# A change to a kernel

A Trainium2 kernel in raw Bass. Each change is traced through the code before it is run; then its result is given, and at the end why.

## The inputs

From the reference program:

~~~python
kernel_name = 'mk_metaformer_d2_conv_nchw256_7f2a2e'
~~~

The reference program's inputs, by name, type and shape:

~~~text
x: float32 [2, 256, 48, 48]
L0_conv_w_qkv: float32 [768, 256]
L0_conv_w_lepe: float32 [256, 1, 3, 3]
L0_conv_b_lepe: float32 [256]
L0_conv_w_proj: float32 [256, 256]
L0_conv_b_proj: float32 [256]
L0_ffn_Wr: float32 [256, 8]
L0_ffn_br: float32 [8]
L0_ffn_ln_g: float32 [8, 256]
L0_ffn_ln_b: float32 [8, 256]
L0_ffn_W1: float32 [8, 256, 1024]
L0_ffn_b1: float32 [8, 1024]
L0_ffn_W2: float32 [8, 1024, 256]
L0_ffn_b2: float32 [8, 256]
L1_conv_Wq: float32 [256, 256]
L1_conv_Wk: float32 [256, 256]
L1_conv_Wv: float32 [256, 256]
L1_conv_Wout: float32 [256, 768]
L1_conv_bout: float32 [256]
L1_ffn_router_w: float32 [8, 256]
L1_ffn_w1: float32 [8, 256, 256]
L1_ffn_b1: float32 [8, 256]
L1_ffn_w2: float32 [8, 256, 256]
L1_ffn_b2: float32 [8, 256]
~~~

## The kernel

This version passes the check below. Parts that the changes do not touch are left out, as marked.

~~~python
from contextlib import ExitStack
import concourse.bass as bass
from concourse import mybir
F32 = mybir.dt.float32
F16 = mybir.dt.float16
ALU = mybir.AluOpType
ACT = mybir.ActivationFunctionType
AX = mybir.AxisListType
ds = bass.ds
P = 128
B, C, HW = 2, 256, 48
N = HW * HW
T = B * N
CT = C // P
HEADS, HD = 8, 32
CH = 8 * HW
NCH = T // CH
QC = N // CH
KT = N // P
TT = T // P
SUB = CH // P
PAIRS = B * HEADS // 2
SCALE = float(HD) ** -0.5
E = 8
# ... lines 25 to 28 left out
        self.nc, self.keep, self.n, self.phase = nc, keep, 0, []
    def sem(self, name):
        self.n += 1
        self.phase.append(self.nc.alloc_semaphore(name=f"{name}_{self.n}"))
        return self.phase[-1]
    def block(self):
        with self.nc.Block() as block:
            @block.sync
            def _(sp):
                for sem in self.phase:
                    sp.sem_inc(sem, 1)
        return self.nc.Block()
    def end_phase(self):
        with self.nc.Block() as block:
            @block.sync
            def _(sp):
                for sem in self.phase:
                    sp.sem_clear(sem)
        for sem in self.phase:
            self.nc.release_semaphore(sem)
        self.phase.clear()
    def sb(self, ctx, name, shape, dt=F32):
        self.n += 1
        return ctx.enter_context(self.nc.sbuf_tensor(f"{name}_{self.n}", shape, dt))
    def ps(self, ctx, name, shape, dt=F32):
# ... lines 54 to 57 left out
def split_matmul(pe, out, w_hi, w_lo, x_hi, x_lo, first, last):
    pe.matmul(out, w_hi, x_hi, start=first, stop=False)
    pe.matmul(out, w_hi, x_lo, start=False, stop=False)
    return pe.matmul(out, w_lo, x_hi, start=False, stop=last)
def layer_norm(core, src, hi, lo, ones, eps_tile, keep32=None, add_back=False, one=None):
# ... lines 63 to 73 left out
        block = ctx.enter_context(core.block())
# ... lines 75 to 111 left out
        def _(act):
            with act.Fori(0, NCH // 2) as i:
                for b in range(2):
                    act.wait_ge(centred_ready, 2 * i + b + 2)
                    act.wait_ge(var_ready, 2 * i + 1)
                    act.activation(square[:, b], centred[:, b], ACT.Square).then_inc(square_ready, 1)
                for b in range(2):
                    act.wait_ge(var_ready, 2 * i + b + 2)
                    act.wait_ge(rstd_ready, 2 * i + 1)
                    act.activation(std[:, b], var_ps[:, b, 0:CH], ACT.Sqrt, bias=eps_tile[:, 0:1]).then_inc(std_ready, 1)
                for b in range(2):
                    act.wait_ge(norm_ready, 2 * i + b + 2)
                    act.activation(hi[:, :, ds((2 * i + b) * CH, CH)], centred[:, b], ACT.Copy).then_inc(hi_ready, 1)
        @block.gpsimd
        def _(pool):
            with pool.Fori(0, NCH // 2) as i:
                for b in range(2):
                    chunk = ds((2 * i + b) * CH, CH)
                    if keep32 is not None:
                        pool.wait_ge(norm_ready, 2 * i + b + 2)
                        copy(pool, keep32[:, :, chunk], centred[:, b], one).then_inc(back_ready, 1)
                    if add_back:
                        pool.wait_ge(norm_ready, 2 * i + b + 2)
                        pool.tensor_tensor(src[:, :, chunk], src[:, :, chunk], centred[:, b],
                                           ALU.add).then_inc(back_ready, 1)
                    pool.wait_ge(hi_ready, 2 * i + b + 2)
                    pool.tensor_tensor(lo[:, :, chunk], centred[:, b], hi[:, :, chunk],
                                       ALU.subtract).then_inc(lo_ready, 1)
def split_weights(core, pairs):
    nc = core.nc
    with ExitStack() as ctx:
        stages = [core.sb(ctx, "stage", list(src.shape)) for src, _, _ in pairs]
        loaded = [core.sem("loaded") for _ in pairs]
        hi_ready, lo_ready = core.sem("w_hi_ready"), core.sem("w_lo_ready")
        block = ctx.enter_context(core.block())
        @block.sync
        def _(sp):
            for (src, _, _), stage, ready in zip(pairs, stages, loaded):
                sp.dma_start(stage[:], src).then_inc(ready, 16)
        @block.scalar
        def _(act):
            for (_, hi, _), stage, ready in zip(pairs, stages, loaded):
                act.wait_ge(ready, 16 + 1)
                act.activation(hi, stage[:], ACT.Copy).then_inc(hi_ready, 1)
        @block.vector
        def _(dve):
            for n, ((_, hi, lo), stage) in enumerate(zip(pairs, stages)):
                dve.wait_ge(hi_ready, n + 2)
                dve.tensor_tensor(lo, stage[:], hi, ALU.subtract).then_inc(lo_ready, 1)
def project(core, xh, xl, wqk, wv, qk_dram, v_dram, v_cm, sigmoid, k_tok=None):
# ... lines 162 to 187 left out
        block = ctx.enter_context(core.block())
# ... lines 189 to 289 left out
        def _(pool):
            if k_tok is not None:
                with pool.Fori(0, NCH // 2) as i:
                    for b in range(2):
                        c = 2 * i + b
                        pool.wait_ge(kt_hi, c + 2)
                        pool.tensor_tensor(k_tok[1][:, ds(c * SUB, SUB), :], k_gate[:, b],
                                           k_tok[0][:, ds(c * SUB, SUB), :], ALU.subtract).then_inc(kt_lo, 1)
# ... lines 298 to 321 left out
def softmax_attention(core, qk_dram, v_dram, v_cm, w_tap, b_tap, out_cm, ident, den_ones_dram, den_spread_dram):
    nc = core.nc
    with ExitStack() as ctx:
# ... lines 325 to 334 left out
        rden = core.sb(ctx, "rden", [P, CH])
# ... lines 336 to 350 left out
        block = ctx.enter_context(core.block())
# ... lines 352 to 388 left out
        def _(pe):
# ... lines 390 to 396 left out
            def max_products(banks, b, h, tile, third):
                for j in range(2):
                    mm = pe.matmul(banks[:, j, 0:CH], qs[b][0:3 * HD, h, ds(tile * P, P)],
# ... lines 400 to 402 left out
            def values(g, qc, b, kt):
# ... lines 404 to 412 left out
                for h in range(2):
                    mm = pe.matmul(acc_ps[low + h * HD:low + (h + 1) * HD, 0:CH], den_ones[:, qc],
                                   prob[:, kt % 3, h], start=qc == 0 and kt == 0, stop=qc == QC - 1 and kt == KT - 1)
                mm.then_inc(valued, 1)
            def spread(g, k, b, qc):
# ... lines 418 to 482 left out
        def _(act):
# ... lines 484 to 497 left out
            def pair_steps(g, b, last):
                chunk = (2 * g + b) * QC
# ... lines 500 to 636 left out
def window_norms(core, qk_dram, k_tok, masks, mask_dram, head_sum_dram, rden):
# ... lines 638 to 640 left out
    ROWS = len(WINDOWS) * HEADS
    W = len(WINDOWS)
    with ExitStack() as ctx:
        head_sum = core.sb(ctx, "head_sum", [P, W * CT, ROWS])
# ... lines 645 to 650 left out
        const_in, cleared, boxed, multiplied, summed, guarded, inverted, q_whole = (
            core.sem(n) for n in ("const_in", "cleared", "boxed", "multiplied", "summed", "guarded", "inverted", "q_whole"))
        q_in = [core.sem("q_in") for _ in range(2)]
        block = ctx.enter_context(core.block())
        @block.sync
        def _(sp):
            sp.dma_start(masks[:], mask_dram).then_inc(const_in, 16)
            sp.dma_start(head_sum[:], head_sum_dram).then_inc(const_in, 16)
            with sp.Fori(0, NCH) as c:
                for m in range(CT):
                    sp.wait_ge(q_whole, CT * c + 1)
                    for half in range(2):
                        sp.dma_start(q_half[:, m, half], qk_dram[half, m * P:(m + 1) * P, ds(c * CH, CH)]).then_inc(q_in[m], 16)
        @block.tensor
        def _(pe):
# ... lines 666 to 671 left out
            for image in range(B):
                for qc in range(QC):
                    c = image * QC + qc
                    for m in range(CT):
                        for w in range(W):
                            pe.wait_ge(multiplied, CT * W * c + 1)
                            steps = [s for s in window_steps(qc) if w in s[2]]
                            for n, (kt, key, _) in enumerate(steps):
                                r0, r1 = parts[w][key] if n else (0, CH // HW)
                                cols = slice(r0 * HW, r1 * HW)
                                for half in range(2):
                                    mm = pe.matmul(box_ps[:, m * W + w, cols],
# ... lines 684 to 692 left out
        def _(pool):
            pool.memset(rden[:], 0.0).then_inc(cleared, 1)
# ... lines 695 to 713 left out
def window_attention(core, qk_dram, v_dram, masks, o_dram):
    nc = core.nc
    W = len(WINDOWS)
# ... lines 717 to 720 left out
    S, M = len(plan), len(items)
# ... lines 722 to 731 left out
    mine = {who: [m for m in range(M) if on_pool[m] == who] for who in (False, True)}
    with ExitStack() as ctx:
# ... lines 734 to 745 left out
        loaded = [core.sem("loaded") for _ in range(2)]
        block = ctx.enter_context(core.block())
# ... lines 748 to 752 left out
        def _(sp):
            def load(g, b):
                tok = ds(g % B * N, N)
                for h in range(2):
                    row = (g // B * 4 + 2 * b + h) * HD
                    for dst, first, order in ((qs[b], 0, (0, 0, 1)), (ks[b], C, (0, 1, 0))):
                        for part, half in enumerate(order):
                            sp.dma_start(dst[part * HD:(part + 1) * HD, h, :],
                                         qk_dram[half, ds(first + row, HD), tok]).then_inc(loaded[b], 16)
                sp.dma_start(vs[b][:], v_dram[tok, ds((g // B * 4 + 2 * b) * HD, 2 * HD)].rearrange(
                    "(t p) c -> p t c", p=P)).then_inc(loaded[b], 16)
# ... lines 764 to 780 left out
        def _(pe):
            def scores(pair, n, b):
                qc, kt, _, _ = plan[n]
                pe.wait_ge(copied, pair * S + (n - 1 if n >= 2 else 0) + 1)
                for h in range(2):
                    mm = pe.matmul(s_ps[n % 2][:, h, 0:CH], ks[b][:, h, kt * P:(kt + 1) * P],
                                   qs[b][:, h, qc * CH:(qc + 1) * CH], start=True, stop=True)
                mm.then_inc(scored, 1)
            def values(pair, b):
                scores(pair, 0, b)
                scores(pair, 1, b)
                for m, (n, w) in enumerate(items):
# ... lines 793 to 799 left out
                    pe.wait_ge(masked[who], pair * len(mine[who]) + index + 2)
                    for h in range(2):
                        mm = pe.matmul(acc_ps[lane(w) + h * HD:lane(w) + (h + 1) * HD, w, cols],
                                       vs[b][:, kt, h * HD:(h + 1) * HD],
                                       kept[who][:, index % RING, h, cols], start=first_of[m], stop=last_of[m])
                    mm.then_inc(valued, 1)
            with pe.Fori(0, PAIRS // 2) as g:
                for b in range(2):
                    pe.wait_ge(loaded[b], 13 * 16 * (g + 1) + 1)
                    values(2 * g + b, b)
        @block.scalar
        def _(act):
            with act.Fori(0, PAIRS) as pair:
                def take(qc):
                    for w in range(W):
# ... lines 815 to 817 left out
                        lanes = slice(lane(w), lane(w) + 2 * HD)
                        act.activation(result[lanes, w], acc_ps[lanes, w, 0:CH], ACT.Copy).then_inc(taken, 1)
                for n, (qc, _, _, _) in enumerate(plan):
# ... lines 821 to 823 left out
                    for who, sem in ((False, masked_dve), (True, masked_pool)):
                        act.wait_ge(sem, pair * len(mine[who]) + (done_by(who, n - 3) if n >= 3 else 0) + 1)
                    act.activation(whole[:, n % 3], s_ps[n % 2][:, :, 0:CH], ACT.Copy).then_inc(copied, 1)
                take(QC - 1)
        def mask_items(engine, who, sem):
            with engine.Fori(0, PAIRS) as pair:
                for index, m in enumerate(mine[who]):
                    n, w = items[m]
                    engine.wait_ge(copied, pair * S + n + 2)
                    before = mine[who][index - RING] + 1 if index >= RING else 0
                    engine.wait_ge(valued, pair * M + before + 1)
                    cols = slice(rows[m][0] * HW, rows[m][1] * HW)
                    mask = masks[:, slots[w, plan[n][2]], cols].unsqueeze(1).broadcast_to(
                        [P, 2, (rows[m][1] - rows[m][0]) * HW])
                    engine.tensor_tensor(kept[who][:, index % RING, :, cols], whole[:, n % 3, :, cols], mask,
                                         ALU.mult).then_inc(sem, 1)
        @block.vector
        def _(dve):
            mask_items(dve, False, masked_dve)
# ... lines 843 to 860 stand in the diff
                        sp.wait_ge(made, 4 * i + 1)
                        sp.dma_start(stage[:, b], o_dram[:, ds((2 * i + b) * CH, CH)].rearrange(
# ... lines 863 to 868 stand in the diff
                    if scaled_too:
                        for k in range(tiles):
                            pe.wait_ge(scaled, (2 * i + b) * tiles + k - 1) if b or k >= 3 else \
                                pe.wait_ge(scaled, 2 * i * tiles + 1)
                            pe.matmul(r_ps[:, k % 3, 0:CH], spread[:, k], rden[:, chunk],
                                      start=True, stop=True).then_inc(spreaded, 1)
                        pe.wait_ge(scaled, (2 * i + b + 1) * tiles + 1)
                    for m in range(CT):
                        pe.wait_ge(added, 4 * i + 1)
                        for k in range(tiles):
                            src = stage[:, b, k] if scaled_too else o_cm[:, k, chunk]
                            mm = pe.matmul(y_ps[:, 2 * b + m, 0:CH], weight[:, k, m * P:(m + 1) * P], src,
                                           start=k == 0, stop=k == tiles - 1)
                        mm.then_inc(made, 1)
        @block.vector
        def _(dve):
            with dve.Fori(0, NCH // 2) as i:
                for b in range(2):
                    if scaled_too:
                        dve.wait_ge(fetched[b], 16 * (i + 1) + 1)
                        for k in range(tiles):
                            dve.wait_ge(spreaded, (2 * i + b) * tiles + k + 2)
                            dve.tensor_tensor(stage[:, b, k], stage[:, b, k], r_ps[:, k % 3, 0:CH],
                                              ALU.mult).then_inc(scaled, 1)
                    for m in range(CT):
                        dve.wait_ge(made, 4 * i + 2 * b + m + 2)
                        x = x_cm[:, m, ds((2 * i + b) * CH, CH)]
                        dve.scalar_tensor_tensor(out=x, in0=y_ps[:, 2 * b + m, 0:CH], scalar=bias[:, m:m + 1], in1=x,
                                                 op0=ALU.add, op1=ALU.add).then_inc(added, 1)
def route(core, th, tl, wr, br, comb, iota):
    nc = core.nc
    wr_hi, wr_lo = wr
    with ExitStack() as ctx:
        big = [P, TT, E]
        small = [P, TT]
# ... lines 904 to 906 left out
        made, step, exped = core.sem("made"), core.sem("step"), core.sem("exped")
        block = ctx.enter_context(core.block())
# ... lines 909 to 911 left out
        def _(pe):
            with pe.Fori(0, TT) as t:
                out = l_ps[:, ds(t * E, E)]
                tok = ds(t * P, P)
                for k in range(CT):
                    pe.matmul(out, th[:, k, tok], wr_hi[:, k, :], start=k == 0, stop=False)
                    pe.matmul(out, tl[:, k, tok], wr_hi[:, k, :], start=False, stop=False)
                    mm = pe.matmul(out, th[:, k, tok], wr_lo[:, k, :], start=False, stop=k == CT - 1)
                mm.then_inc(made, 1)
        @block.scalar
        def _(act):
            act.wait_ge(step, 3 + 1)
            act.activation(prob[:], work[:], ACT.Exp).then_inc(exped, 1)
        @block.vector
        def _(dve):
            count = 0
            def then(ins):
                nonlocal count
                count += 1
                ins.then_inc(step, 1)
                dve.wait_ge(step, count + 1)
            dve.wait_ge(made, TT + 1)
# ... lines 934 to 936 left out
            else:
                then(dve.tensor_tensor(logits[:], scores, br.unsqueeze(1).broadcast_to(big), ALU.add))
            then(dve.tensor_reduce(top[:], logits[:], AX.X, ALU.max))
            then(dve.tensor_tensor(work[:], logits[:], wide(top), ALU.subtract))
            dve.wait_ge(exped, 1 + 1)
            then(dve.tensor_reduce(total[:], prob[:], AX.X, ALU.add))
            then(dve.reciprocal(total[:], total[:]))
            then(dve.tensor_tensor(prob[:], prob[:], wide(total), ALU.mult))
            for hot in (hot1, hot2):
                then(dve.tensor_tensor(work[:], logits[:], wide(top), ALU.is_lt))
                then(dve.scalar_tensor_tensor(out=work[:], in0=work[:], scalar=float(E), in1=experts,
                                              op0=ALU.mult, op1=ALU.add))
                then(dve.tensor_reduce(index[:], work[:], AX.X, ALU.min))
                then(dve.tensor_tensor(hot[:], experts, wide(index), ALU.is_equal))
                if hot is hot1:
                    then(dve.scalar_tensor_tensor(out=logits[:], in0=hot[:], scalar=-3.0e38, in1=logits[:],
                                                  op0=ALU.mult, op1=ALU.add))
                    then(dve.tensor_reduce(top[:], logits[:], AX.X, ALU.max))
            then(dve.tensor_tensor(hot1[:], hot1[:], hot2[:], ALU.add))
            then(dve.tensor_tensor(prob[:], prob[:], hot1[:], ALU.mult))
            then(dve.tensor_reduce(total[:], prob[:], AX.X, ALU.add))
            then(dve.tensor_scalar(total[:], total[:], 1e-12, None, ALU.max))
            then(dve.reciprocal(rest[:], total[:]))
            then(dve.tensor_tensor(comb[:], prob[:], wide(rest), ALU.mult))
def experts(core, x_cm, xh, xl, comb, w1, b1, w2, b2, hidden, ident, one, ln_g=None, ln_b=None):
# ... lines 962 to 967 stand in the diff
        acc = core.sb(outer, "acc", [P, TT, C])
        with ExitStack() as ctx:
            w1_in = core.sb(ctx, "w1_in", [P, CT, hidden])
            w2_in = core.sb(ctx, "w2_in", [P, MT, C])
            w1s = [[core.sb(ctx, "w1s", [P, CT, hidden], F16) for _ in range(2)] for _ in range(2)]
            w2s = [[core.sb(ctx, "w2s", [P, MT, C], F16) for _ in range(2)] for _ in range(2)]
            b1_all = core.sb(ctx, "b1_all", [P, E, MT])
            bias1 = core.sb(ctx, "bias1", [P, 2, MT])
            h32 = core.sb(ctx, "h32", [P, 2, CH])
            hh = core.sb(ctx, "hh", [P, 2, MT, CH], F16)
            hl = core.sb(ctx, "hl", [P, 2, MT, CH], F16)
            g_all = core.sb(ctx, "g_all", [P, E, CT])
            b_all = core.sb(ctx, "b_all", [P, E, CT])
            h_ps = core.ps(ctx, "h_ps", [P, HR, 512])
            y_ps = core.ps(ctx, "y_ps", [P, 3, 512])
            bias_ps = core.ps(ctx, "bias_ps", [P, 512])
# ... lines 984 to 991 stand in the diff
            def _(sp):
                sp.dma_start(b1_all[:], b1).then_inc(small_in, 16)
                if norm:
                    sp.dma_start(g_all[:], ln_g).then_inc(small_in, 16)
                    sp.dma_start(b_all[:], ln_b).then_inc(small_in, 16)
                for e in range(E):
                    sp.wait_ge(split, 4 * e + 1)
                    sp.wait_ge(bias_ready, e + 1)
                    sp.dma_start(w1_in[:], w1_v[e]).then_inc(w_in, 16)
                    sp.dma_start(w2_in[:], w2_v[e]).then_inc(w_in, 16)
            @block.gpsimd
            def _(pool):
                pool.wait_ge(small_in, (48 if norm else 16) + 1)
                def prepare(i, b):
# ... lines 1006 to 1012 stand in the diff
                            pool.tensor_tensor(w1_in[:, k], w1_in[:, k], g_all[:, ds(e, 1), k].broadcast_to([P, hidden]),
                                               ALU.mult).then_inc(scaled, 1)
                        pool.wait_ge(scaled, 2 * (e + 1) + 1)
                    copy(pool, w1s[b][0][:], w1_in[:], one).then_inc(split, 1)
                    copy(pool, w2s[b][0][:], w2_in[:], one).then_inc(split, 1)
                    pool.wait_ge(split, 4 * e + 2 + 1)
                    pool.tensor_tensor(w1s[b][1][:], w1_in[:], w1s[b][0][:], ALU.subtract).then_inc(split, 1)
                    pool.tensor_tensor(w2s[b][1][:], w2_in[:], w2s[b][0][:], ALU.subtract).then_inc(split, 1)
                prepare(0, 0)
                prepare(0, 1)
                with pool.Fori(1, E // 2) as i:
# ... lines 1024 to 1026 left out
            def _(pe):
                if norm:
                    pe.wait_ge(small_in, 48 + 1)
                def bias_products(e):
                    pe.wait_ge(w_in, 32 * (e + 1) + 1)
                    pe.wait_ge(bias_ready, e + 1)
                    for m in range(MT):
                        for k in range(CT):
                            mm = pe.matmul(bias_ps[:, m:m + 1], w1_in[:, k, m * P:(m + 1) * P],
                                           b_all[:, ds(e, 1), k], start=k == 0, stop=k == CT - 1)
# ... lines 1037 to 1075 stand in the diff
            @block.scalar
            def _(act):
                act.wait_ge(small_in, (48 if norm else 16) + 1)
                with act.Fori(0, E // 2) as i:
                    for b in range(2):
                        e = 2 * i + b
                        act.wait_ge(bias_ready, e + 2)
                        with act.Fori(0, NCH // 2) as j:
                            for s in range(2):
                                c = e * NCH + 2 * j + s
                                for m in range(MT):
                                    act.wait_ge(h_made, c * MT + m + 2)
                                    act.wait_ge(h_split, c * MT + m - 1 + 1) if (s or m >= 2) else \
                                        act.wait_ge(h_split, 2 * MT * (e * (NCH // 2) + j) + 1)
                                    bank = h_ps[:, m % HR, 0:CH] if MT >= HR else h_ps[:, s * MT + m, 0:CH]
# ... lines 1091 to 1097 stand in the diff
            def _(dve):
                dve.memset(acc[:], 0.0).then_inc(zeroed, 1)
                dve.wait_ge(zeroed, 1 + 1)
                dve.wait_ge(small_in, (48 if norm else 16) + 1)
                def bias(e, half):
                    b1_one = b1_all[:, ds(e, 1), :].rearrange("p e m -> p (e m)")
                    if norm:
                        dve.wait_ge(bias_made, e + 2)
# ... lines 1106 to 1136 stand in the diff
                expert_steps(E // 2 - 1, False)
        core.end_phase()
        add_tokens(core, x_cm, acc, ident, comb, b2)
        core.end_phase()
def add_tokens(core, x_cm, acc, ident, comb, b2):
    nc = core.nc
    with ExitStack() as ctx:
        stage = core.sb(ctx, "stage", [P, 2, SUB, C])
        weights = core.sb(ctx, "weights", [P, 2, SUB, P])
        turned_weights = core.sb(ctx, "turned_weights", [P, 2, CH])
        b2_rows = core.sb(ctx, "b2_rows", [P, C])
# ... lines 1148 to 1151 left out
        staged, turned, added = core.sem("staged"), core.sem("turned"), core.sem("added")
        block = ctx.enter_context(core.block())
        @block.sync
        def _(sp):
            sp.wait_ge(cleared, 2 + 1)
            sp.dma_start(b2_rows[0:E, :], b2).then_inc(b2_in, 16)
        @block.scalar
        def _(act):
            with act.Fori(0, NCH // 2) as i:
                for b in range(2):
                    act.wait_ge(turned, 2 * i + 1)
                    act.activation(stage[:, b], acc[:, ds((2 * i + b) * SUB, SUB), :], ACT.Copy).then_inc(staged, 1)
                for b in range(2):
                    act.wait_ge(w_turned, 2 * i + b + 2)
                    act.wait_ge(turned, 2 * i + 1)
                    act.activation(turned_weights[:, b], w_ps[:, b, 0:CH], ACT.Copy).then_inc(w_ready, 1)
        @block.gpsimd
        def _(pool):
            pool.memset(weights[:], 0.0).then_inc(cleared, 1)
            pool.memset(b2_rows[:], 0.0).then_inc(cleared, 1)
        @block.tensor
        def _(pe):
            pe.wait_ge(b2_in, 16 + 1)
            with pe.Fori(0, NCH // 2) as i:
                for b in range(2):
                    pe.wait_ge(weighed, 2 * i + b + 2)
                    pe.wait_ge(w_ready, 2 * i + 1)
                    for t in range(SUB):
                        mm = pe.transpose(w_ps[:, b, t * P:(t + 1) * P], weights[:, b, t], ident[:])
                    mm.then_inc(w_turned, 1)
                for b in range(2):
                    pe.wait_ge(staged, 2 * i + b + 2)
                    pe.wait_ge(w_ready, 2 * i + b + 2)
                    pe.wait_ge(added, 2 * i + 1)
                    for k in range(CT):
                        pe.matmul(t_ps[:, b, k, 0:CH], b2_rows[:, k * P:(k + 1) * P], turned_weights[:, b],
                                  start=True, stop=False)
                        for t in range(SUB):
                            mm = pe.matmul(t_ps[:, b, k, t * P:(t + 1) * P], stage[:, b, t, k * P:(k + 1) * P], ident[:],
                                           start=False, stop=t == SUB - 1)
                    mm.then_inc(turned, 1)
        @block.vector
        def _(dve):
            dve.wait_ge(cleared, 2 + 1)
            with dve.Fori(0, NCH // 2) as i:
                for b in range(2):
                    dve.wait_ge(w_turned, 2 * i + 1)
                    dve.tensor_copy(weights[:, b, :, 0:E], comb[:, ds((2 * i + b) * SUB, SUB), :]).then_inc(weighed, 1)
                for b in range(2):
                    dve.wait_ge(turned, 2 * i + b + 2)
                    x = x_cm[:, :, ds((2 * i + b) * CH, CH)]
                    dve.tensor_tensor(x, t_ps[:, b, :, 0:CH], x, ALU.add).then_inc(added, 1)
def metaformer(nc, ins, out):
    with ExitStack() as keep:
        core = Core(nc, keep)
        qk_dram = nc.dram_tensor("qk_scratch", [2, 2 * C, T], F16, kind="Internal").ap()
        v_dram = nc.dram_tensor("v_scratch", [T, C], F32, kind="Internal").ap()
        o_dram = nc.dram_tensor("o_scratch", [3, C, T], F32, kind="Internal").ap()
        x_cm = core.sb(keep, "x_cm", [P, CT, T])
        ones = core.sb(keep, "ones", [P, P])
        ones32 = core.sb(keep, "ones32", [P, HD])
        ident = core.sb(keep, "ident", [P, P])
        iota = core.sb(keep, "iota", [P, E])
        eps5, eps6 = core.sb(keep, "eps5", [P, 1]), core.sb(keep, "eps6", [P, 1])
        small = {}
# ... lines 1217 to 1222 stand in the diff
            def _(sp):
                for b in range(B):
                    for k in range(CT):
                        sp.dma_start(x_cm[:, k, b * N:(b + 1) * N], ins["x"][b, k * P:(k + 1) * P, :]).then_inc(loaded, 16)
                for name, src in (("b_proj", "L0_conv_b_proj"), ("b_out", "L1_conv_bout"), ("b_tap", "L0_conv_b_lepe")):
# ... lines 1228 to 1234 stand in the diff
                pool.memset(ones32[:], 1.0).then_inc(const_set, 1)
                pool.memset(eps5[:], 1e-5).then_inc(const_set, 1)
                pool.memset(eps6[:], 1e-6).then_inc(const_set, 1)
                pool.memset(ident[:], 0.0).then_inc(ident_zero, 1)
                pool.wait_ge(ident_zero, 1 + 1)
                pool.affine_select(out=ident[:], in_=ident[:], compare_op=ALU.not_equal, fill=1.0, base=0,
                                   pattern=[[-1, P]], channel_multiplier=1).then_inc(const_set, 1)
                pool.iota(iota[:], pattern=[[1, E]], base=0, channel_multiplier=0,
                          allow_small_or_imprecise_dtypes=True).then_inc(const_set, 1)
        core.end_phase()
        with ExitStack() as ctx:
            v_cm = core.sb(ctx, "v_cm", [P, CT, T])
            with ExitStack() as proj:
# ... lines 1248 to 1254 stand in the diff
                project(core, xh, xl, wqk, wv, qk_dram, v_dram, v_cm, sigmoid=False)
                core.end_phase()
            out_cm = core.sb(ctx, "out_cm", [P, CT * T])
# ... lines 1258 to 1322 stand in the diff
        stored = core.sem("stored")
        with core.block() as block:
            @block.sync
            def _(sp):
                for b in range(B):
# ... lines 1328 to 1340 stand in the diff
        for delta, sub in window_parts(w):
            key = sub * P + np.arange(P)
            query = np.arange(CH)
            dy = (key // HW)[:, None] + 8 * delta - (query // HW)[None, :]
            dx = (key % HW)[:, None] - (query % HW)[None, :]
            seen = (dy >= -(w // 2)) & (dy < w // 2) & (dx >= -(w // 2)) & (dx < w // 2)
            tiles.append(seen.astype(np.float16))
    return np.ascontiguousarray(np.stack(tiles, 1))
def kernel(**inputs):
# ... lines 1350 to 1360 left out
    head_sum = np.zeros((P, 3 * CT, 3 * HEADS), np.float32)
    for k in range(3 * CT):
        for p in range(P):
            head_sum[p, k, (k * P + p) // HD] = 1.0
    head_spread = np.zeros((P, 3 * CT, P), np.float32)
# ... lines 1366 to 1378 left out
        "w_qk0": by_tile(q0, k0), "w_v0": tiled(v0),
        "w_proj": tiled(a["L0_conv_w_proj"].T), "L0_conv_b_proj": by_channel(a["L0_conv_b_proj"]),
        "L0_conv_w_lepe": tiled(a["L0_conv_w_lepe"].reshape(C, 9)), "L0_conv_b_lepe": by_channel(a["L0_conv_b_lepe"]),
        "w_r0": tiled(a["L0_ffn_Wr"]), "L0_ffn_br": a["L0_ffn_br"].reshape(1, E),
        "w_qk1": by_tile(a["L1_conv_Wq"].T, a["L1_conv_Wk"].T), "w_v1": tiled(a["L1_conv_Wv"].T),
        "w_out": tiled(a["L1_conv_Wout"].T), "L1_conv_bout": by_channel(a["L1_conv_bout"]),
        "w_r1": tiled(a["L1_ffn_router_w"].T),
# ... lines 1386 to 1393 left out
    ins = {k: nc.dram_tensor(f"in_{k}", v.shape, mybir.dt.from_np(v.dtype), kind="ExternalInput").ap()
# ... lines 1395 to 1399 left out
~~~

## The check

Each version is built for the chip and then run in the instruction-level simulator with its race detector on. The run must end, and the outputs must be finite and agree with the reference within bounds. A version can fail by a data race, a semaphore race, a deadlock, NaN or inf, wrong values, a read of memory that it has not written, or a refusal by the build. The simulator fills memory that was never written with NaN and refuses most reads of bytes that still belong to an earlier tile.

## Change 1, to the kernel above

~~~diff
--- before.py
+++ after.py
@@ -843,18 +843,21 @@
         @block.gpsimd
         def _(pool):
             mask_items(pool, True, masked_pool)
-def project_out(core, x_cm, weight, bias, tiles, o_cm=None, o_dram=None, rden=None, spread=None):
+def project_out(core, x_cm, weight, bias, tiles, o_cm=None, o_dram=None, rden=None, spread=None, fetch=()):
     nc = core.nc
     scaled_too = o_dram is not None
     with ExitStack() as ctx:
         stage = core.sb(ctx, "stage", [P, 2, tiles, CH]) if scaled_too else None
         y_ps = core.ps(ctx, "y_ps", [P, 4, 512])
         r_ps = core.ps(ctx, "r_ps", [P, 3, 512])
-        made, added, spreaded, scaled = (core.sem(n) for n in ("made", "added", "spreaded", "scaled"))
+        made, added, spreaded, scaled, const_in = (
+            core.sem(n) for n in ("made", "added", "spreaded", "scaled", "const_in"))
         fetched = [core.sem("fetched") for _ in range(2)]
         block = ctx.enter_context(core.block())
         @block.sync
         def _(sp):
+            for dst, src in fetch:
+                sp.dma_start(dst[:], src).then_inc(const_in, 16)
             if scaled_too:
                 with sp.Fori(0, NCH // 2) as i:
                     for b in range(2):
@@ -863,6 +866,8 @@
                             "(k p) t -> p k t", p=P)).then_inc(fetched[b], 16)
         @block.tensor
         def _(pe):
+            if fetch:
+                pe.wait_ge(const_in, 16 * len(fetch) + 1)
             with pe.Fori(0, NCH // 2) as i:
                 for b in range(2):
                     chunk = ds((2 * i + b) * CH, CH)
@@ -962,6 +967,7 @@
     nc = core.nc
     MT = hidden // P
     HR = 4
+    FIRST = NCH // 4 if ln_g is not None else NCH // 2
     w1_v = w1.rearrange("e (k p) h -> e p k h", p=P)
     w2_v = w2.rearrange("e (k p) c -> e p k c", p=P)
     with ExitStack() as outer:
@@ -984,8 +990,9 @@
             small_in, w_in = core.sem("small_in"), core.sem("w_in")
             zeroed = core.sem("zeroed")
             scaled, split, bias_made, bias_ready = (core.sem(n) for n in ("scaled", "split", "bias_made", "bias_ready"))
-            h_made, h_ready, h_hi, h_split, y_made, y_taken = (
-                core.sem(n) for n in ("h_made", "h_ready", "h_hi", "h_split", "y_made", "y_taken"))
+            h_made, h_ready, h_hi, h_split, y_taken = (
+                core.sem(n) for n in ("h_made", "h_ready", "h_hi", "h_split", "y_taken"))
+            y_made = [core.sem("y_made") for _ in range(2)]
             block = ctx.enter_context(core.block())
             norm = ln_g is not None
             @block.sync
@@ -1006,7 +1013,8 @@
                     e = 2 * i + b
                     pool.wait_ge(w_in, 32 * (e + 1) + 1)
                     if not isinstance(i, int):
-                        pool.wait_ge(y_made, TT * (2 * i - 1 + b) + 1)
+                        for made in y_made:
+                            pool.wait_ge(made, TT // 2 * (2 * i - 1 + b) + 1)
                     if norm:
                         pool.wait_ge(bias_made, e + 2)
                         for k in range(CT):
@@ -1037,39 +1045,48 @@
                     mm.then_inc(bias_made, 1)
                 if norm:
                     bias_products(0)
+                def hidden_products(b, e, j, s):
+                    c = e * NCH + 2 * j + s
+                    chunk = ds((2 * j + s) * CH, CH)
+                    for m in range(MT):
+                        pe.wait_ge(h_ready, 2 * MT * (e * (NCH // 2) + j) + 1) if s * MT + m < HR else \
+                            pe.wait_ge(h_ready, c * MT + m + 2 - HR)
+                        for k in range(CT):
+                            mm = split_matmul(pe, h_ps[:, m % HR, 0:CH] if MT >= HR else h_ps[:, s * MT + m, 0:CH],
+                                              w1s[b][0][:, k, m * P:(m + 1) * P], w1s[b][1][:, k, m * P:(m + 1) * P],
+                                              xh[:, k, chunk], xl[:, k, chunk], k == 0, k == CT - 1)
+                        mm.then_inc(h_made, 1)
+                def output_products(b, e, j, s):
+                    c = e * NCH + 2 * j + s
+                    pe.wait_ge(h_split, (c + 1) * MT + 1)
+                    for t in range(SUB):
+                        pe.wait_ge(y_taken, c * SUB + 1)
+                        tok = slice(t * P, (t + 1) * P)
+                        for m in range(MT):
+                            pe.matmul(y_ps[:, t, 0:C], hh[:, s, m, tok], w2s[b][0][:, m, :], start=m == 0, stop=False)
+                            pe.matmul(y_ps[:, t, 0:C], hl[:, s, m, tok], w2s[b][0][:, m, :], start=False, stop=False)
+                            mm = pe.matmul(y_ps[:, t, 0:C], hh[:, s, m, tok], w2s[b][1][:, m, :],
+                                           start=False, stop=m == MT - 1)
+                        mm.then_inc(y_made[s], 1)
+                def part_of_chunks(b, e, j0, j1):
+                    hidden_products(b, e, j0, 0)
+                    with pe.Fori(j0, j1 - 1) as j:
+                        hidden_products(b, e, j, 1)
+                        output_products(b, e, j, 0)
+                        hidden_products(b, e, j + 1, 0)
+                        output_products(b, e, j, 1)
+                    hidden_products(b, e, j1 - 1, 1)
+                    output_products(b, e, j1 - 1, 0)
+                    output_products(b, e, j1 - 1, 1)
                 def expert_steps(i, next_too):
                     for b in range(2):
                         e = 2 * i + b
-                        half_of_chunks(i, b, e, 0, NCH // 4)
-                        if norm and (b == 0 or next_too):
-                            bias_products(e + 1)
-                        half_of_chunks(i, b, e, NCH // 4, NCH // 2)
-                def half_of_chunks(i, b, e, j0, j1):
-                        with pe.Fori(j0, j1) as j:
-                            pe.wait_ge(split, 4 * (e + 1) + 1)
-                            for s in range(2):
-                                c = e * NCH + 2 * j + s
-                                chunk = ds((2 * j + s) * CH, CH)
-                                for m in range(MT):
-                                    pe.wait_ge(h_ready, 2 * MT * (e * (NCH // 2) + j) + 1) if s * MT + m < HR else \
-                                        pe.wait_ge(h_ready, c * MT + m + 1 - HR + 1)
-                                    for k in range(CT):
-                                        mm = split_matmul(pe, h_ps[:, m % HR, 0:CH] if MT >= HR else h_ps[:, s * MT + m, 0:CH],
-                                                          w1s[b][0][:, k, m * P:(m + 1) * P], w1s[b][1][:, k, m * P:(m + 1) * P],
-                                                          xh[:, k, chunk], xl[:, k, chunk], k == 0, k == CT - 1)
-                                    mm.then_inc(h_made, 1)
-                            for s in range(2):
-                                c = e * NCH + 2 * j + s
-                                pe.wait_ge(h_split, (c + 1) * MT + 1)
-                                for t in range(SUB):
-                                    pe.wait_ge(y_taken, c * SUB + 1)
-                                    tok = slice(t * P, (t + 1) * P)
-                                    for m in range(MT):
-                                        pe.matmul(y_ps[:, t, 0:C], hh[:, s, m, tok], w2s[b][0][:, m, :], start=m == 0, stop=False)
-                                        pe.matmul(y_ps[:, t, 0:C], hl[:, s, m, tok], w2s[b][0][:, m, :], start=False, stop=False)
-                                        mm = pe.matmul(y_ps[:, t, 0:C], hh[:, s, m, tok], w2s[b][1][:, m, :],
-                                                       start=False, stop=m == MT - 1)
-                                    mm.then_inc(y_made, 1)
+                        part_of_chunks(b, e, 0, FIRST)
+                        if b == 0 or next_too:
+                            if norm:
+                                bias_products(e + 1)
+                        if FIRST < NCH // 2:
+                            part_of_chunks(b, e, FIRST, NCH // 2)
                 with pe.Fori(0, E // 2 - 1) as i:
                     expert_steps(i, True)
                 expert_steps(E // 2 - 1, False)
@@ -1091,7 +1108,7 @@
                                     act.activation(h32[:, m % 2], bank, ACT.Gelu,
                                                    bias=bias1[:, b, m:m + 1]).then_inc(h_ready, 1)
                                     if m == 0:
-                                        act.wait_ge(y_made, 2 * SUB * (e * (NCH // 2) + j) + 1)
+                                        act.wait_ge(y_made[s], SUB * (e * (NCH // 2) + j) + 1)
                                     act.wait_ge(h_ready, c * MT + m + 2)
                                     act.activation(hh[:, s, m], h32[:, m % 2], ACT.Copy).then_inc(h_hi, 1)
             @block.vector
@@ -1106,31 +1123,38 @@
                         dve.tensor_tensor(bias1[:, half], bias_ps[:, 0:MT], b1_one, ALU.add).then_inc(bias_ready, 1)
                     else:
                         dve.tensor_copy(bias1[:, half], b1_one).then_inc(bias_ready, 1)
-                def half_of_chunks(b, e, j0, j1):
-                    with dve.Fori(j0, j1) as j:
-                        for s in range(2):
-                            c = e * NCH + 2 * j + s
-                            dve.wait_ge(y_made, 2 * SUB * (e * (NCH // 2) + j) + 1)
-                            for m in range(MT):
-                                dve.wait_ge(h_hi, c * MT + m + 2)
-                                dve.tensor_tensor(hl[:, s, m], h32[:, m % 2], hh[:, s, m],
-                                                  ALU.subtract).then_inc(h_split, 1)
-                        for s in range(2):
-                            c = e * NCH + 2 * j + s
-                            for t in range(SUB):
-                                dve.wait_ge(y_made, c * SUB + t + 2)
-                                tile = ds((2 * j + s) * SUB + t, 1)
-                                weight = comb[:, tile, ds(e, 1)].rearrange("p t e -> p (t e)")
-                                mine = acc[:, tile, :].rearrange("p t c -> p (t c)")
-                                dve.scalar_tensor_tensor(out=mine, in0=y_ps[:, t, 0:C], scalar=weight, in1=mine,
-                                                         op0=ALU.mult, op1=ALU.add).then_inc(y_taken, 1)
+                def split_hidden(e, j, s):
+                    c = e * NCH + 2 * j + s
+                    dve.wait_ge(y_made[s], SUB * (e * (NCH // 2) + j) + 1)
+                    for m in range(MT):
+                        dve.wait_ge(h_hi, c * MT + m + 2)
+                        dve.tensor_tensor(hl[:, s, m], h32[:, m % 2], hh[:, s, m], ALU.subtract).then_inc(h_split, 1)
+                def add_output(e, j, s):
+                    for t in range(SUB):
+                        dve.wait_ge(y_made[s], SUB * (e * (NCH // 2) + j) + t + 2)
+                        tile = ds((2 * j + s) * SUB + t, 1)
+                        weight = comb[:, tile, ds(e, 1)].rearrange("p t e -> p (t e)")
+                        mine = acc[:, tile, :].rearrange("p t c -> p (t c)")
+                        dve.scalar_tensor_tensor(out=mine, in0=y_ps[:, t, 0:C], scalar=weight, in1=mine,
+                                                 op0=ALU.mult, op1=ALU.add).then_inc(y_taken, 1)
+                def part_of_chunks(e, j0, j1):
+                    split_hidden(e, j0, 0)
+                    with dve.Fori(j0, j1 - 1) as j:
+                        split_hidden(e, j, 1)
+                        add_output(e, j, 0)
+                        split_hidden(e, j + 1, 0)
+                        add_output(e, j, 1)
+                    split_hidden(e, j1 - 1, 1)
+                    add_output(e, j1 - 1, 0)
+                    add_output(e, j1 - 1, 1)
                 def expert_steps(i, next_too):
                     for b in range(2):
                         e = 2 * i + b
-                        half_of_chunks(b, e, 0, NCH // 4)
+                        part_of_chunks(e, 0, FIRST)
                         if b == 0 or next_too:
                             bias(e + 1, 1 - b)
-                        half_of_chunks(b, e, NCH // 4, NCH // 2)
+                        if FIRST < NCH // 2:
+                            part_of_chunks(e, FIRST, NCH // 2)
                 bias(0, 0)
                 with dve.Fori(0, E // 2 - 1) as i:
                     expert_steps(i, True)
@@ -1217,6 +1241,10 @@
         for name, shape in (("b_proj", [P, CT]), ("b_out", [P, CT]), ("b_tap", [P, CT]), ("w_tap", [P, CT, 9]),
                             ("br", [P, E])):
             small[name] = core.sb(keep, name, shape)
+        wqk1 = [core.sb(keep, "wqk1", [P, 4 * CT * P], F16) for _ in range(2)]
+        wv1 = [core.sb(keep, "wv1", [P, CT, C], F16) for _ in range(2)]
+        wr0, wr1 = ([core.sb(keep, "wr", [P, CT, E], F16) for _ in range(2)] for _ in range(2))
+        w_proj = core.sb(keep, "w_proj", [P, CT, C])
         loaded, const_set, ident_zero = core.sem("loaded"), core.sem("const_set"), core.sem("ident_zero")
         with core.block() as block:
             @block.sync
@@ -1228,7 +1256,8 @@
                     sp.dma_start(small[name][:], ins[src]).then_inc(loaded, 16)
                 sp.dma_start(small["w_tap"][:], ins["L0_conv_w_lepe"]).then_inc(loaded, 16)
                 sp.dma_start(small["br"][:], ins["L0_ffn_br"].broadcast_to([P, E])).then_inc(loaded, 16)
-                sp.wait_ge(loaded, 16 * 9 + 1)
+                sp.dma_start(w_proj[:], ins["w_proj"]).then_inc(loaded, 16)
+                sp.wait_ge(loaded, 16 * 10 + 1)
             @block.gpsimd
             def _(pool):
                 pool.memset(ones[:], 1.0 / C).then_inc(const_set, 1)
@@ -1248,7 +1277,9 @@
                 xh, xl = core.sb(proj, "xh", [P, CT, T], F16), core.sb(proj, "xl", [P, CT, T], F16)
                 wqk = [core.sb(proj, "wqk", [P, 4 * CT * P], F16) for _ in range(2)]
                 wv = [core.sb(proj, "wv", [P, CT, C], F16) for _ in range(2)]
-                split_weights(core, [(ins["w_qk0"], wqk[0][:], wqk[1][:]), (ins["w_v0"], wv[0][:], wv[1][:])])
+                split_weights(core, [(ins["w_qk0"], wqk[0][:], wqk[1][:]), (ins["w_v0"], wv[0][:], wv[1][:]),
+                                     (ins["w_qk1"], wqk1[0][:], wqk1[1][:]), (ins["w_v1"], wv1[0][:], wv1[1][:]),
+                                     (ins["w_r0"], wr0[0][:], wr0[1][:]), (ins["w_r1"], wr1[0][:], wr1[1][:])])
                 core.end_phase()
                 layer_norm(core, x_cm, xh, xl, ones, eps6)
                 core.end_phase()
@@ -1258,65 +1289,49 @@
             softmax_attention(core, qk_dram, v_dram, v_cm, small["w_tap"], small["b_tap"], out_cm, ident,
                               ins["den_ones"], ins["den_spread"])
             core.end_phase()
-            weight = core.sb(ctx, "w_proj", [P, CT, C])
-            load_weight(core, weight, ins["w_proj"])
-            core.end_phase()
-            project_out(core, x_cm, weight, small["b_proj"], CT, o_cm=out_cm[:].rearrange("p (k t) -> p k t", k=CT))
+            project_out(core, x_cm, w_proj, small["b_proj"], CT, o_cm=out_cm[:].rearrange("p (k t) -> p k t", k=CT))
             core.end_phase()
         with ExitStack() as ctx:
             comb = core.sb(ctx, "comb", [P, TT, E])
             xh, xl = core.sb(ctx, "xh", [P, CT, T], F16), core.sb(ctx, "xl", [P, CT, T], F16)
             with ExitStack() as inner:
                 t32 = core.sb(inner, "t32", [P, CT, T])
-                wr = [core.sb(inner, "wr", [P, CT, E], F16) for _ in range(2)]
-                split_weights(core, [(ins["w_r0"], wr[0][:], wr[1][:])])
-                core.end_phase()
                 layer_norm(core, x_cm, xh, xl, ones, eps5, keep32=t32, one=ones32[:, 0:1])
                 core.end_phase()
-                route(core, xh, xl, wr, small["br"][:], comb, iota)
+                route(core, xh, xl, wr0, small["br"][:], comb, iota)
                 core.end_phase()
                 layer_norm(core, t32, xh, xl, ones, eps5)
                 core.end_phase()
             experts(core, x_cm, xh, xl, comb, ins["L0_ffn_W1"], ins["L0_ffn_b1"], ins["L0_ffn_W2"], ins["L0_ffn_b2"],
                     1024, ident, ones32[:, 0:1], ins["L0_ffn_ln_g"], ins["L0_ffn_ln_b"])
         with ExitStack() as ctx:
-            k_tok = [core.sb(ctx, "k_tok", [P, TT, C], F16) for _ in range(2)]
-            with ExitStack() as proj:
-                xh, xl = core.sb(proj, "xh", [P, CT, T], F16), core.sb(proj, "xl", [P, CT, T], F16)
-                wqk = [core.sb(proj, "wqk", [P, 4 * CT * P], F16) for _ in range(2)]
-                wv = [core.sb(proj, "wv", [P, CT, C], F16) for _ in range(2)]
-                split_weights(core, [(ins["w_qk1"], wqk[0][:], wqk[1][:]), (ins["w_v1"], wv[0][:], wv[1][:])])
-                core.end_phase()
-                layer_norm(core, x_cm, xh, xl, ones, eps6)
-                core.end_phase()
-                project(core, xh, xl, wqk, wv, qk_dram, v_dram, None, sigmoid=True, k_tok=k_tok)
-                core.end_phase()
             rden = core.sb(ctx, "rden", [P, T])
             with ExitStack() as windows:
                 masks = core.sb(windows, "masks", [P, len(window_slots()), CH], F16)
-                window_norms(core, qk_dram, k_tok, masks, ins["masks"], ins["head_sum"], rden)
-                core.end_phase()
+                with ExitStack() as tokens:
+                    k_tok = [core.sb(tokens, "k_tok", [P, TT, C], F16) for _ in range(2)]
+                    with ExitStack() as proj:
+                        xh, xl = core.sb(proj, "xh", [P, CT, T], F16), core.sb(proj, "xl", [P, CT, T], F16)
+                        layer_norm(core, x_cm, xh, xl, ones, eps6)
+                        core.end_phase()
+                        project(core, xh, xl, wqk1, wv1, qk_dram, v_dram, None, sigmoid=True, k_tok=k_tok)
+                        core.end_phase()
+                    window_norms(core, qk_dram, k_tok, masks, ins["masks"], ins["head_sum"], rden)
+                    core.end_phase()
                 window_attention(core, qk_dram, v_dram, masks, o_dram)
                 core.end_phase()
-            weight = core.sb(ctx, "w_out", [P, 3 * CT, C])
-            load_weight(core, weight, ins["w_out"])
-            core.end_phase()
+            w_out = core.sb(ctx, "w_out", [P, 3 * CT, C])
             spread = core.sb(ctx, "spread", [P, 3 * CT, P])
-            load_weight(core, spread, ins["head_spread"])
-            core.end_phase()
-            project_out(core, x_cm, weight, small["b_out"], 3 * CT, o_dram=o_dram.rearrange("w c t -> (w c) t"),
-                        rden=rden, spread=spread)
+            project_out(core, x_cm, w_out, small["b_out"], 3 * CT, o_dram=o_dram.rearrange("w c t -> (w c) t"),
+                        rden=rden, spread=spread, fetch=((w_out, ins["w_out"]), (spread, ins["head_spread"])))
             core.end_phase()
         with ExitStack() as ctx:
             comb = core.sb(ctx, "comb", [P, TT, E])
             xh, xl = core.sb(ctx, "xh", [P, CT, T], F16), core.sb(ctx, "xl", [P, CT, T], F16)
             with ExitStack() as inner:
-                wr = [core.sb(inner, "wr", [P, CT, E], F16) for _ in range(2)]
-                split_weights(core, [(ins["w_r1"], wr[0][:], wr[1][:])])
-                core.end_phase()
                 layer_norm(core, x_cm, xh, xl, ones, eps5, add_back=True)
                 core.end_phase()
-                route(core, xh, xl, wr, None, comb, iota)
+                route(core, xh, xl, wr1, None, comb, iota)
                 core.end_phase()
             experts(core, x_cm, xh, xl, comb, ins["L1_ffn_w1"], ins["L1_ffn_b1"], ins["L1_ffn_w2"], ins["L1_ffn_b2"],
                     256, ident, ones32[:, 0:1])
@@ -1328,13 +1343,6 @@
                     for k in range(CT):
                         sp.dma_start(out[b, k * P:(k + 1) * P, :], x_cm[:, k, b * N:(b + 1) * N]).then_inc(stored, 16)
                 sp.wait_ge(stored, 64 + 1)
-def load_weight(core, dst, src):
-    loaded = core.sem("weight_loaded")
-    with core.block() as block:
-        @block.sync
-        def _(sp):
-            sp.dma_start(dst[:], src).then_inc(loaded, 16)
-            sp.wait_ge(loaded, 16 + 1)
 def window_masks(np):
     tiles = []
     for w in WINDOWS:
~~~

### Trace

1. The hunks in order:
- `project_out` gains `fetch`, a semaphore `const_in`, DMAs on sync and a wait on tensor.
- `experts` gains `FIRST`: 3 with `ln_g` (NCH // 4), else 6.
- `y_made` becomes two semaphores, one per chunk parity `s`.
- The weight preparation on gpsimd waits on both.
- The tensor queue's `half_of_chunks` becomes `hidden_products`, `output_products` and `part_of_chunks`, in software-pipelined order.
- The scalar wait before `hh` uses `y_made[s]`.
- The vector queue is reordered the same way.
- `metaformer` allocates `wqk1`, `wv1`, `wr0`, `wr1` and `w_proj` for the whole kernel, and the first load phase fetches `w_proj` (count 9 to 10).
- `split_weights` takes six pairs in one call.
- Later phases lose their weight loads; `k_tok` sits in an inner stack, `masks` opens earlier; `load_weight` goes.

2. `fetch`. Sync issues two DMAs, each adding 16 to `const_in`, and `block()` adds 1. The tensor engine waits for `16 * 2 + 1 = 33`. The DMA page of the Trainium skill warns that partial counts of shared semaphores prove nothing; 33 is the full sum of both, so both have landed. All reads of `w_out` and `spread` are by the tensor engine, after the wait. With an empty `fetch` no wait is emitted. Closed.

3. Load phase: 2 images × 2 tiles = 4, three small biases, `w_tap`, `br`, `w_proj`: 10 transfers, matching `16 * 10 + 1`. `w_proj` is read only by the first `project_out`, phases later.

4. `split_weights` with six pairs. Each stage has its own `loaded` semaphore of 16 + 1. Scalar raises `hi_ready` in pair order, and vector waits `n + 2`, from 2 to 7. Names: `wqk1`, `wv1`, `wr0`, `wr1` are written here and read by `project` and `route` under those names. The shapes and operand kinds match the removed calls. Closed.

5. Space. The persistent additions per partition are 4096 + 2048 + 128 + 2048 = 8320 bytes. For the first `experts`: `x_cm`, `xh`+`xl` and `acc` are 3 × 36864 = 110592; `comb` 1152; `w1_in`+`w2_in` 16384; `w1s`+`w2s` 32768; `h32` 3072; `hh`+`hl` 24576; small tables about 450; constants about 1300; with the 8320 about 198600. Against roughly 208 KiB = 212992 this fits. The attention and window phases have allocations in left-out lines, so their totals cannot be formed.

6. Counts of `y_made`. Each expert has 6 chunks per parity × 3 tiles = 18 increments on each semaphore. gpsimd waits `TT // 2 * (2 * i - 1 + b) + 1`; for i=1, b=0 that is 18 + 1, expert 0 complete, whose half `b=0` is to be overwritten. For i=1, b=1 it is 37, expert 1 complete. Correct on both parities.

7. Does the pipeline deadlock? With MT = 8, expert 0, first part j0=0, j1=3. The tensor queue runs H(0,0); trip j=0: H(0,1), O(0,0), H(1,0), O(0,1); trip j=1: H(1,1), O(1,0), H(2,0), O(1,1); then H(2,1), O(2,0), O(2,1). Vector runs S(0,0); S(0,1), A(0,0), S(1,0), A(0,1); and so on.
- O(0,0) waits `h_split >= 9`, that is S(0,0), first on vector.
- H(1,0) waits `h_ready >= 17`, that is both first chunks activated. Scalar at (0,1) waits `y_made[1] >= 1`, met by the initial 1.
- Scalar at (1,0) waits `y_made[0] >= 4`, from O(0,0), which precedes H(1,0).
- O(0,1), c=1, waits `y_taken >= 4`, from A(0,0), which vector runs before S(1,0).
- O(1,0), c=2, waits `y_taken >= 7`, from A(0,1), which needs only O(0,1).
The last trip is drained by the three trailing calls. No cycle.

8. Banks and buffers. For MT = 8, H at m ≥ 4 waits `c * 8 + m - 2`, that is m-4 activated, before bank m % 4 is reused. For MT = 2, H(j+1,0) waits `4 * (6e + j + 1) + 1`, all four banks read. `y_ps[:, t]` is rewritten only after the previous chunk's three tiles are taken. `hh[:, s]` and `hl[:, s]` are guarded by `y_made[s] >= 3 * (6e + j) + 1`, the previous same-parity output. Closed.

9. Vector `bias(e + 1, 1 - b)`. `bias1[:, 1 - b]` was last read by scalar for expert e-1, and vector has by then split chunks of expert e, which follow on scalar. For the second network FIRST = 6 puts it after all chunks; the sync load then comes later, but scalar waits `bias_ready` and nothing needed for that is behind it.

10. Who orders the weights `w1s`, `w2s` before the tensor engine? The removed loop opened with `pe.wait_ge(split, 4 * (e + 1) + 1)`. In the new text, `hidden_products` waits only on `h_ready`; `output_products` only on `h_split` and `y_taken`; `part_of_chunks` and `expert_steps` wait on nothing else. `bias_products` waits `w_in` and `bias_ready`, neither of which is raised by the split. Does some indirect chain cover it?

11. Follow expert 0 with norm. gpsimd: `wait_ge(w_in, 33)`, then `wait_ge(bias_made, 2)`, then scales `w1_in`, waits `scaled`, then `copy(pool, w1s[b][0][:], ...)` raising `split`. The tensor engine: `bias_products(0)` raises `bias_made` with its last matmul, then H(0,0) waits `h_ready >= 1`, already met by the initial 1, and reads `w1s[0][0]`. gpsimd cannot even begin scaling before `bias_made`. So the stationary reads are issued while the writes of the same bytes lie ahead, ordered by nothing.

12. Does anything downstream order it? `h_ready` comes from scalar, which waits `bias_ready` and `h_made`; vector's `bias` waits `bias_made`. None waits `split`. Sync waits `split` for its next load, but `w_in` reaches the tensor queue only in the next `bias_products`, after the first half. With `norm` false the tensor queue has not even that wait.

13. How does it show? The bytes of `w1s` lie in space earlier phases may have used, so whether they hold NaN or old finite data depends on addresses in left-out lines. What the printed lines fix is a tensor-engine read and gpsimd write of `w1s[0][0]` with no order. The engines, by the Trainium skill's architecture overview, run independently and meet only through semaphores.

14. Weighing. Loads, counts, pipeline order and banks close. The dropped `split` wait is certain on every schedule, first in the first `experts`. The forecast is a data race on `w1s`; next likeliest is a complaint about stale or unwritten bytes there, or NaN from them.

Verdict before the run: it fails with a data race (chance of passing: 4 in 100).

### Result

The version read memory that it had not written, or went out of bounds.

~~~text
RuntimeError: Attempt to read data for sbuf tensor w1s_207 (id: 95) accessed memory that's potentially conflicting with
  - rstd_191 (line 52, 
~~~

## Trying a fix

Steps 10 to 12 found it. `w1s_207` is read by the tensor engine with no wait on `split`, before gpsimd's first write, so its bytes still belong to `rstd_191`. The text after "line 52" is cut. One wait per expert must also cover `w2s`.

~~~diff
--- before.py
+++ after.py
@@ -1082,4 +1082,5 @@
                     for b in range(2):
                         e = 2 * i + b
+                        pe.wait_ge(split, 4 * (e + 1) + 1)
                         part_of_chunks(b, e, 0, FIRST)
                         if b == 0 or next_too:
~~~

gpsimd adds 4 to `split` per expert, so `4 * (e + 1) + 1` means both halves of both weights are written before `hidden_products` starts. `bias_products(e + 1)` still precedes the wait that depends on `bias_made`, and `prepare` for expert e needs only outputs of expert e - 2, so no cycle appears. Space is unchanged. The remaining risk is a fault in the new chunk order or in later phases that the early stop hid; the counts traced there close. Chance of passing: 88 in 100.

The patched version passed the check.

The run confirms that the missing wait was the fault and that the counts and chunk order pass once it is back; the patched version was not run on a chip. The patch cures it and keeps the pipeline. It holds the hidden products until `w2s` is split too; a separate, later wait in front of `output_products` could cover `w2s`. "`prepare` for expert e needs only outputs of expert e - 2" is false: it also waits `w_in` and, with `norm`, `bias_made`.

## Why change 1 failed

The simulator refuses most reads of bytes that still belong to an earlier tensor; the message and the check's text give that rule. Before the change, `pe.wait_ge(split, 4 * (e + 1) + 1)` at the head of each trip kept the matmuls behind all four split increments of their expert. A chip would be harmed too: by the Trainium skill's architecture overview the engines run in parallel and synchronize only through semaphores, so stale bytes could be multiplied.

The trace in hindsight. Steps 10 to 12 reached the cause; the forecast of the kind of failure was wrong. Step 13 said that "whether they hold NaN or old finite data depends on addresses in left-out lines" and step 14 put the race first.

Step 11 already held the contrary fact: gpsimd "cannot even begin scaling before `bias_made`", while the first matmul waits for nothing after it. Nothing printed writes this `w1s` before that. Never-written bytes would be NaN-filled and most reads of bytes of an earlier tensor are refused. Telling the two apart needed addresses; seeing that the read could come before any write did not.

Step 5 also listed the expert phase's buffers without asking whose bytes they reuse after `layer_norm` closes. Step 7's "needs only O(0,1)" left out S(1,0), which vector runs before A(0,1); S(1,0) needs H(1,0), which comes earlier on the tensor queue, so there is still no cycle. The patched version passed, so no second fault showed.

To carry over. When a loop is rewritten, list every wait the old body held and find each one's successor. If a buffer's first read can precede its first write, forecast the unwritten or stale read ahead of the race.
